# A change to a kernel

A Trainium2 kernel in raw Bass. Each change is traced through the code before it is run; then its result is given, and at the end why.

## The kernel

This version passes the check below. Parts that the changes do not touch are left out, as marked.

~~~python
from contextlib import ExitStack
import numpy as np
import concourse.bass as bass
from concourse import mybir
F32 = mybir.dt.float32
I32 = mybir.dt.int32
BF16 = mybir.dt.bfloat16
ALU = mybir.AluOpType
ACT = mybir.ActivationFunctionType
AX = mybir.AxisListType
P = 128
D = 128
# ... lines 13 to 23 left out
def bc(ap, shape):
    return ap.to_broadcast(shape)
class Plan:
    def __init__(self, nc, ctx, x, src, edge_attr):
# ... lines 28 to 33 left out
        self.NB = -(-self.N // P)
# ... lines 35 to 38 left out
        def sb(name, shape, dt=F32):
            return ctx.enter_context(nc.sbuf_tensor(name, shape, dt))
        def dram(name, shape, dt=F32):
            return nc.dram_tensor(name, shape, dt, kind="Internal").ap()
        NB, TB, NP, TT = self.NB, self.TB, self.NP, self.TT
        self.banks = [ctx.enter_context(nc.psum_tensor(f"bank{b}", [P, 512], F32)) for b in range(8)]
# ... lines 45 to 52 left out
        self.x_sb = sb("x_sb", [P, NB, D])
        self.hn = sb("hn", [P, NB, D])
        self.res = sb("res", [P, NB, D])
# ... lines 56 to 79 left out
def wait(eng, sem, value):
    if isinstance(value, int) and value <= 0:
        return
    eng.wait_ge(sem, value)
# ... lines 84 to 117 left out
    def link(ins):
        count[0] += 1
        ins.then_inc(sem, 1)
        eng.wait_ge(sem, count[0])
    return link
def setup_graph(nc, pl, sems, x, src, dst, edge_weight, node_vec):
    sem = Stage(nc, sems)
    TB, NB = pl.TB, pl.NB
# ... lines 126 to 130 left out
    with ExitStack() as ctx:
        def sb(name, shape, dt=F32):
            return sem.tensor(ctx, name, shape, dt)
# ... lines 134 to 184 left out
        before = sb("before", [P, NB])
# ... lines 186 to 191 left out
        tables, marks, rows = sem("tables_stored"), sem("marks_stored"), sem("rows_stored")
# ... lines 193 to 206 left out
        ps = pl.banks
        with nc.Block() as block:
            @block.sync
            def _(sp):
# ... lines 211 to 234 left out
                sp.dma_start(pl.x_sb[0:pl.N - full * P, full, :], x[full * P:pl.N, :]).then_inc(small_loaded, 16)
                sp.dma_start(pl.node_vec_sb[:, 0:full], node_vec[0:full * P].rearrange("(b p) -> p b", p=P),
                             allow_slow_non_contiguous=True).then_inc(small_loaded, 16)
                sp.dma_start(pl.node_vec_sb[0:pl.N - full * P, full:full + 1],
                             node_vec[full * P:pl.N].rearrange("(p b) -> p b", b=1),
                             allow_slow_non_contiguous=True).then_inc(small_loaded, 16)
# ... lines 241 to 249 left out
                sp.dma_start(pl.row_tab.rearrange("(k p) -> k p", p=P), tile_rows_t[:, :]).then_inc(rows, 16)
                sp.wait_ge(rows, 16)
# ... lines 252 to 259 left out
            def _(pool):
# ... lines 261 to 282 left out
                for half, (lo, hi) in enumerate(halves):
# ... lines 284 to 292 left out
            def _(v):
# ... lines 294 to 297 left out
                v.memset(pl.x_sb[:, pl.N // P:NB, :], 0.0)
# ... lines 299 to 318 left out
                link(v.tensor_scalar(prev_dst[:, :], ps[0][:, 0:TB], -1.0, None, ALU.add))
                link(v.tensor_tensor(prev_dst[:, 1:TB], prev_dst[:, 1:TB], ps[0][:, 64:64 + TB - 1], ALU.add))
# ... lines 321 to 335 left out
                link(v.tensor_copy(prev_lr[:, :], ps[1][:, 0:TB]))
                link(v.tensor_tensor(prev_lr[:, 1:TB], prev_lr[:, 1:TB], ps[1][:, 64:64 + TB - 1], ALU.add))
# ... lines 338 to 342 left out
                link(v.tensor_copy(totals[:, :], ps[2][:, 64:64 + TB]))
                link(v.tensor_tensor_scan(running[:, :], ones_row[:, 0:TB], totals[:, :], 0.0, ALU.mult, ALU.add))
                link(v.tensor_tensor(running[:, :], running[:, :], totals[:, :], ALU.subtract))
                link(v.tensor_tensor(window[:, :], running[:, :], ps[2][:, 0:TB], ALU.add))
# ... lines 347 to 353 left out
                v.tensor_copy(tb_i[:, :], ps[6][:, 256:256 + NB]).then_inc(tb_ready, 1)
                v.tensor_copy(tb_f[:, :], ps[6][:, 256:256 + NB])
                def part_row(row, tile, rank, w):
                    link(v.tensor_scalar(row, tile, 1.0 / G, 0.5 / G - 0.5, ALU.mult, ALU.add))
                    link(v.tensor_scalar(row, row, MAGIC, None, ALU.add))
                    link(v.tensor_scalar(row, row, MAGIC, None, ALU.subtract))
                    link(v.scalar_tensor_tensor(row, row, float(G * P - G), tile, ALU.mult, ALU.add))
                    return v.scalar_tensor_tensor(row, rank, float(G), row, ALU.mult, ALU.add)
# ... lines 362 to 365 left out
                v.tensor_copy(tile_rows_t[:, :], ps[3][0:2 * TB, 0:P]).then_inc(rows_copied, 1)
                for n, out in enumerate((pl.src_col, pl.rank_col, pl.last_col, pl.weight_col)):
                    for half in range(2):
                        v.wait_ge(turned, 2 * n + half + 1)
                        lo, hi = (0, 4) if half == 0 else (4, TB)
                        v.tensor_copy(out[:, lo * P:hi * P], ps[4 + half][:, 0:(hi - lo) * P]).then_inc(turned_used, 1)
# ... lines 372 to 374 left out
                for half, (lo, hi) in enumerate(halves):
                    n, h = hi - lo, slice(lo, hi)
                    v.wait_ge(searched[half], 16 * n)
                    link(v.tensor_tensor(hit[:, h, :], found[:, h, 0:P], bc(node_id[:, h].unsqueeze(2), [P, n, P]), ALU.is_le))
                    link(v.tensor_reduce(cnt[:, h], hit[:, h, :], AX.X, ALU.add))
                    link(v.tensor_scalar(pe_pos[:, h], cnt[:, h], -1.0, None, ALU.add))
                    link(v.tensor_tensor(hit[:, h, :], bc(pl.iota_free[:, :].unsqueeze(1), [P, n, P]),
                                         bc(pe_pos[:, h].unsqueeze(2), [P, n, P]), ALU.is_equal))
# ... lines 383 to 387 left out
                link(v.tensor_copy(row_start[:, :], ps[6][:, 0:NB]))
                link(v.tensor_tensor(row_start[:, 1:NB], row_start[:, 1:NB], ps[6][:, 64:64 + NB - 1], ALU.add))
# ... lines 390 to 404 left out
                link(v.tensor_copy(n_tot[:, :], ps[7][:, 64:64 + NB]))
                link(v.tensor_tensor_scan(n_run[:, :], ones_row[:, 0:NB], n_tot[:, :], 0.0, ALU.mult, ALU.add))
                link(v.tensor_tensor(before[:, :], n_run[:, :], n_tot[:, :], ALU.subtract))
                link(v.tensor_tensor(before[:, :], before[:, :], ps[7][:, 0:NB], ALU.add))
                link(v.tensor_tensor(compact[:, :], node_id[:, :], before[:, :], ALU.subtract))
                link(v.tensor_tensor(compact[:, :], compact[:, :], bc(n_run[:, NB - 1:NB], [P, NB]), ALU.add))
# ... lines 411 to 415 left out
            def _(pe):
                sem.clear_last(pe)
                def shift(bank, vals, n, done):
                    pe.matmul(ps[bank][:, 0:n], shift_m[:, :], vals[:, 0:n], start=True, stop=True)
                    pe.matmul(ps[bank][:, 64:64 + n - 1], corner_m[:, :], vals[:, 0:n - 1], start=True, stop=True
                              ).then_inc(done, 1)
                def prefix(bank, vals, n, done):
                    pe.matmul(ps[bank][:, 0:n], below_m[:, :], vals[:, 0:n], start=True, stop=True)
                    pe.matmul(ps[bank][:, 64:64 + n], ones_m[:, :], vals[:, 0:n], start=True, stop=True
# ... lines 425 to 427 left out
                shift(0, dst_last1, TB, shifted)
                pe.wait_ge(last_ready, 2)
                shift(1, lr_last, TB, shifted)
                pe.wait_ge(starts_ready, 1)
                prefix(2, n_starts, TB, prefix_done)
                for b in range(NB):
                    for g in range(TB):
                        if b == 0:
                            pe.wait_ge(ended_ready, g + 1)
                        ins = pe.matmul(ps[6][:, 256 + b:257 + b], ended[:, g, b * P:(b + 1) * P], ones_b[:, :],
# ... lines 438 to 440 left out
                pe.transpose(ps[3][0:2 * TB, 0:P], tile_rows[:, :], pl.ident[:, :]).then_inc(rows_turned, 1)
                pe.wait_ge(dl_ready, 1)
                for n, tiles in enumerate((src_f, dl[:, :, P:2 * P], last_in_tile, weight)):
                    for half in range(2):
                        wait(pe, turned_used, 2 * n + half - 1)
                        lo, hi = (0, 4) if half == 0 else (4, TB)
                        for g in range(lo, hi):
                            ins = pe.transpose(ps[4 + half][:, (g - lo) * P:(g - lo + 1) * P], tiles[:, g, :],
# ... lines 449 to 451 left out
                shift(6, row_end, NB, end_shifted)
# ... lines 453 to 455 left out
def edge_sweep(nc, pl, sems, kind, H, tab, q_tab, part_tab, last_rows, scale, w):
    sem = Stage(nc, sems)
    TW = tab.shape[1]
# ... lines 459 to 466 left out
    S = SLOTS
    with ExitStack() as ctx:
        def sb(name, shape, dt=F32):
            return sem.tensor(ctx, name, shape, dt)
        rows = [sb(f"rows{u}", [P, G, TW]) for u in range(S)]
# ... lines 472 to 524 left out
        step = sem("score_step")
# ... lines 526 to 551 left out
        with nc.Block() as block:
            @block.sync
            def _(sp):
                window = [sp.alloc_register(sem.name(f"window{t}")) for t in range(G)]
                def load(i, k, u, n):
# ... lines 557 to 568 left out
                    marks = pl.neg_tab[bass.ds(i * G, G), :].unsqueeze(1)
                    sp.dma_start(neg[u][:, :], bc(marks, [G, H, 2 * P])).then_inc(neg_loaded[u], 16)
# ... lines 571 to 616 left out
            def _(pool):
                def gather(i, k, u, n):
# ... lines 619 to 621 left out
                    for t in range(tiles_of(n)):
                        pool.indirect_dma_start(out=rows[u][:, t, :], out_offset=None, in_=tab,
# ... lines 624 to 636 left out
            def _(act):
                def build_hot_t(i, k, u, n):
# ... lines 639 to 641 left out
                    act.activation(gap[:, :], ranks[u][:, :], ACT.Abs, bias=pl.minus_id[:, 0:1]).then_inc(gap_done, 1)
# ... lines 643 to 645 left out
                    act.activation(hot_t[u % 2][:, :], gap[:, :], ACT.Relu, scale=-1.0, bias=pl.one[:, 0:1]
                                   ).then_inc(hot_t_built, 1)
                def exps(i, k, u, n):
# ... lines 649 to 651 left out
                    act.activation(prob[:, :], diff[:, :], ACT.Exp, scale=scale).then_inc(exp_done, 1)
# ... lines 653 to 659 left out
                def slopes(i, k, u, n, h):
# ... lines 661 to 663 left out
                    act.activation(prod[h][:, :, :], q_ps[h][:, :].rearrange("p (t d) -> p t d", t=HALF), ACT.Copy, scale=0.2
# ... lines 665 to 668 left out
                def cosines(i, k, u, n):
# ... lines 670 to 672 left out
                    act.activation(attr[u][:, :, 0:64], ang2[u][:, :, :], ACT.Sin, scale=-1.0, bias=pl.half_pi[:, 0:1]
# ... lines 674 to 789 left out
            def _(v):
                def build_hot(i, k, u, n):
                    if n >= S:
                        wait(v, part_done, NPAIR * (i - S + 1))
                    v.tensor_tensor(hot[u][:, :, :], bc(iota_ps.unsqueeze(1), [P, G, P]),
                                    bc(pl.rank_col[:, bass.ds(i * G, G)].unsqueeze(2), [P, G, P]),
# ... lines 796 to 809 left out
                def stepper(i, done=0):
                    at = [done]
                    def then(ins):
                        at[0] += 1
                        ins.then_inc(step, 1)
                        wait(v, step, i * STEPS + at[0])
                    return then
                def scores_gat(i, k, u, n):
# ... lines 818 to 821 left out
                    v.tensor_tensor(s, q_ps[0][:, 0:G * H].rearrange("p (t h) -> p t h", h=H),
                                    rows[u][:, :, D:D + H], ALU.add).then_inc(q_used, 1)
                    wait(v, q_used, i + 1)
                    v.scalar_tensor_tensor(alpha[:, :, :], s, 0.01, s, ALU.mult, ALU.max).then_inc(alpha_done, 1)
                def sums(i, k, u, n):
                    wait(v, gathered[u], 16 * (G * k + tiles_of(n)))
                    for h in range(2):
                        wait(v, q_done, 2 * i + h + 1)
                        q = q_ps[h][:, :].rearrange("p (t d) -> p t d", t=HALF)
                        v.tensor_tensor(q, q, rows[u][:, h * HALF:(h + 1) * HALF, :], ALU.add).then_inc(summed, 1)
                def scores(i, k, u, n, h):
# ... lines 833 to 840 left out
                    if kind == "tconv":
                        e = e_ps[h][:, :].rearrange("p (t d) -> p t d", t=HALF)
                        kv = rows[u][:, t0:t1, :].rearrange("p t (a d) -> p t a d", a=2)
                        v.tensor_tensor(kv, kv, bc(e.unsqueeze(2), [P, HALF, 2, D]), ALU.add).then_inc(e_used, 1)
                        wait(v, e_used, 2 * i + h + 1)
                    if kind == "gatv2":
# ... lines 847 to 849 left out
                        then(v.tensor_tensor(prod[h][:, :, :], prod[h][:, :, :], bc(att_ps.unsqueeze(1), [P, HALF, D]),
                                             ALU.mult))
                    else:
                        v.tensor_tensor(prod[h][:, :, :], q, rows[u][:, t0:t1, 0:D], ALU.mult).then_inc(q_used, 1)
# ... lines 854 to 856 left out
                def angles(i, k, u, n):
# ... lines 858 to 862 left out
                    then(v.tensor_tensor(rel[:, :], rows[u][:, :, D + H], pl.weight_col[:, bass.ds(i * G, G)], ALU.subtract))
                    then(v.tensor_tensor(ang[:, :, :], bc(rel[:, :].unsqueeze(2), [P, G, 64]),
                                         bc(Wt_ps.unsqueeze(1), [P, G, 64]), ALU.mult))
                    then(v.tensor_tensor(a3, ang[:, :, :], bc(bt_ps.unsqueeze(1), [P, G, 64]), ALU.add))
# ... lines 867 to 873 left out
                def messages(i, k, u, n):
# ... lines 875 to 878 left out
                    vals = rows[u][:, :, TW - D:TW] if kind in ("tconv", "mha") else rows[u][:, :, 0:D]
                    p = prob_ps.rearrange("p (t h) -> p t h", h=H)
                    v.tensor_copy(out[:, :, D:D + H], p).then_inc(msg_done, 1)
                    v.tensor_tensor(out[:, :, 0:D].rearrange("p t (h c) -> p t h c", c=C),
                                    vals.rearrange("p t (h c) -> p t h c", c=C),
                                    bc(p.unsqueeze(3), [P, G, H, C]), ALU.mult).then_inc(msg_done, 1)
                    v.tensor_tensor(out[:, :, D + H:W], max_ps.rearrange("p (t h) -> p t h", h=H),
                                    bc(pl.last_col[:, bass.ds(i * G, G)].unsqueeze(2), [P, G, H]), ALU.mult
# ... lines 887 to 927 left out
def node_stage(nc, pl, sems, merge=None, after=None, vectors=(), norm_input=False, proj=None, pieces=(), out=None,
               ffn=None):
    sem = Stage(nc, sems)
    TB, NB = pl.TB, pl.NB
    NT = TB * P
    edges = [0] + [FIRST_CHUNK + -(-(NB - FIRST_CHUNK) * c // (CHUNKS - 1)) for c in range(CHUNKS)]
    chunks = list(zip(edges, edges[1:]))
    most = max(hi - lo for lo, hi in chunks)
    ps = pl.banks
    HALVES = ((0, 4), (4, TB))
    if merge:
        H, scale, last_rows, (last_got, merges, done_blocks) = merge
# ... lines 940 to 943 left out
    if proj:
        weights, biases, dest, gat = proj
        n_out = len(weights)
        n_cols = sum(d in ("k", "v", "xl", "z") for d in dest)
        TW = D + 16 if gat else D * n_cols
        table = pl.gat_tab if gat else (pl.kv_tab if n_cols == 2 else pl.xl_tab)
        q_tab = pl.er_tab if gat else pl.q_tab
    with ExitStack() as ctx:
        def sb(name, shape, dt=F32):
            return sem.tensor(ctx, name, shape, dt)
        if merge:
# ... lines 955 to 966 left out
            att = pl.hn if after == "ffn" else own[:, :, 0:D]
# ... lines 968 to 971 left out
            own_got = [sem.lasting(f"own_gathered{c}")[0] for c in range(len(chunks))]
# ... lines 973 to 979 left out
        std, rstd, shift = sb("std", [P, NB]), sb("rstd", [P, NB]), sb("shift", [P, NB])
        if after == "ffn":
            W1, b1, W2 = ffn
            PARTS = W1.shape[1] // P
            h = pl.res
            below = sb("below", [P, most, D])
            w1, w2, b1_col = sb("w1", [P, PARTS * P]), sb("w2", [P, PARTS, D]), sb("b1_col", [P, PARTS])
# ... lines 987 to 999 stand in the diff
        if proj:
            wcat = sb("wcat", [P, n_out * D])
            bias = sb("bias", [P, n_out * D])
            ht = [sb(f"ht{u}", [P, P]) for u in range(2)]
            q_rows = sb("q_rows", [P, NB, 8 if gat else D])
            t_rows = sb("t_rows", [P, NB, TW])
            if gat:
                a_l, a_r, prod = sb("a_l", [P, D]), sb("a_r", [P, D]), sb("prod", [P, most, D])
# ... lines 1008 to 1014 left out
            in_ps, out_ps = ps[0:2], ps[2:4] if after == "ffn" else ps[2:8]
            x_in = pl.res if gat else pl.hn
            n_loads = n_out + sum(b is not None for b in biases) + (2 if gat else 0)
            if after == "norm":
                gamma_col, beta_col = sb("gamma_col", [P, 1]), sb("beta_col", [P, 1])
# ... lines 1020 to 1022 left out
            place = {"q": (q_rows, 0), "res": (pl.res, 0), "k": (t_rows, 0), "xl": (t_rows, 0), "z": (t_rows, 0), "v": (t_rows, D)}
            groups = []
            for n, (d, b) in enumerate(zip(dest, biases)):
                t, lo = place[d]
                if groups and groups[-1][2] is t and groups[-1][3] + (groups[-1][1] - groups[-1][0]) == lo:
                    groups[-1][1] += D
                else:
                    groups.append([n * D, (n + 1) * D, t, lo, b is not None or after == "norm"])
        def rows_ready(eng, c):
            if gat:
                eng.wait_ge(terms_ready, c + 1)
            else:
                eng.wait_ge(written, chunks[c][1] * len(groups))
# ... lines 1036 to 1042 stand in the diff
                        to = wcat[:, n * D:(n + 1) * D]
                        if len(wt.shape) == 3:
                            to = to.rearrange("d (h k) -> d h k", h=wt.shape[0])
                            wt = wt.rearrange("h d k -> d h k")
                        sp.dma_start(to, wt).then_inc(loaded, 16)
                    for n, b in enumerate(biases):
                        if b is not None:
                            sp.dma_start(bias[:, n * D:(n + 1) * D], b.partition_broadcast(P)).then_inc(loaded, 16)
# ... lines 1051 to 1053 left out
                if after == "norm":
                    for t, a in ((gamma_col, vectors[1]), (beta_col, vectors[2])):
                        sp.dma_start(t[:, :], a.rearrange("(p a) -> p a", a=1), allow_slow_non_contiguous=True
                                     ).then_inc(cols_loaded, 16)
                if after == "ffn":
                    sp.dma_start(w1[:, :], W1).then_inc(ffn_loaded, 16)
# ... lines 1060 to 1065 stand in the diff
                    sp.wait_ge(firsts_zeroed, 1)
                    for t in range(G):
                        rows_t = rank0[0:full_tiles // G, t, :].rearrange("(g n) w -> n g w", n=P // G)
                        sp.dma_start(first[t:P:G, 0:full_blocks, :], rows_t).then_inc(firsts_loaded, 16)
                    for n in range(rest_groups):
                        sp.dma_start(first[n * G:(n + 1) * G, full_blocks, :], rank0[full_tiles // G + n, :, :]
# ... lines 1072 to 1080 left out
                for c, (lo, hi) in enumerate(chunks):
                    if proj:
# ... lines 1083 to 1085 left out
                    if out is not None:
                        sp.wait_ge(stream_ready, c + 1)
                        full = min(hi, pl.N // P)
                        if full > lo:
                            sp.dma_start(out[lo * P:full * P, :].rearrange("(b p) c -> p b c", p=P), pl.x_sb[:, lo:full, :]
                                         ).then_inc(stream_stored, 16)
                            n_stored += 1
                        if lo <= full < hi and pl.N > full * P:
                            sp.dma_start(out[full * P:pl.N, :], pl.x_sb[0:pl.N - full * P, full, :]).then_inc(stream_stored, 16)
                            n_stored += 1
                if proj:
                    sp.wait_ge(stored, 16 * len(chunks))
                if out is not None:
# ... lines 1099 to 1102 left out
            def _(pool):
                if merge:
                    gather_last(pool, pl, part_tab, last_rows, last_got, done_blocks, TB)
                    pool.wait_ge(firsts_stored, 16 * first_dmas)
                    for c, (lo, hi) in enumerate(chunks):
# ... lines 1108 to 1111 left out
                if proj:
                    for c, (lo, hi) in enumerate(chunks):
# ... lines 1114 to 1123 left out
            def _(pe):
                sem.clear_last(pe)
                if after == "norm":
                    pe.wait_ge(loaded, 16 * n_loads)
                    pe.wait_ge(beta_ready, 1)
                    pe.matmul(ps[7][:, 0:n_out * D], beta_wide[:, :], wcat[:, :], start=True, stop=True).then_inc(beta_done, 1)
                if merge:
                    pe.wait_ge(last_got, 16 * TB * (merges + 1))
                    for lo, hi, n_rows, bank in ((0, D, P, 0), (D, D + H, H, 2), (D + H, W, H, 4)):
                        for half, (a, b) in enumerate(HALVES):
                            for g in range(a, b):
                                ins = pe.transpose(ps[bank + half][0:n_rows, (g - a) * P:(g - a + 1) * P],
# ... lines 1136 to 1139 left out
                    for f, bank in ((keep_e, 0), (take_e, 2)):
                        for half, (a, b) in enumerate(HALVES):
                            pe.matmul(ps[bank + half][:, 0:(b - a) * P], head[0:H, :], f[:, a * P:b * P], start=True,
                                      stop=True).then_inc(spread, 1)
                    pe.wait_ge(carried, 2)
                    for half, (a, b) in enumerate(HALVES):
                        for g in range(a, b):
                            ins = pe.transpose(ps[4 + half][:, (g - a) * P:(g - a + 1) * P], num_run[:, g * P:(g + 1) * P],
                                               pl.ident[:, :])
                        ins.then_inc(back, 1)
                    for g in range(TB):
                        pe.transpose(ps[6][:, 2 * g * H:(2 * g + 1) * H], den_run[:, g * P:(g + 1) * P], pl.ident[0:H, 0:H])
# ... lines 1152 to 1157 stand in the diff
                        pe.wait_ge(weights_ready, 1)
                    def turn(b):
                        pe.wait_ge(block_ready, b + 1)
                        wait(pe, turned_copied, b - 1)
                        pe.transpose(in_ps[b % 2][:, 0:P], x_in[:, b, :], pl.ident[:, :]).then_inc(turned, 1)
                    def multiply(c):
                        lo, hi = chunks[c]
                        turn(lo)
                        for b in range(lo, hi):
                            if b + 1 < hi:
                                turn(b + 1)
                            pe.wait_ge(turned_copied, b + 1)
                            wait(pe, written, (b - len(out_ps) + 1) * len(groups))
# ... lines 1171 to 1176 stand in the diff
                    pe.wait_ge(ffn_copied, b + 1)
                    wait(pe, hidden_used, b - 1)
                    for k in range(PARTS):
# ... lines 1180 to 1205 stand in the diff
                        feed_forward(c)
                    c = step - 2
                    if proj and 0 <= c:
                        multiply(c)
            @block.scalar
            def _(act):
                def tiles():
                    n = 0
                    for to, n_rows, bank in ((num, P, 0), (den, H, 2), (top, H, 4)):
                        for half, (a, b) in enumerate(HALVES):
                            n += 1
                            act.wait_ge(turned_tiles, n)
                            act.activation(to[:, a * P:b * P], ps[bank + half][0:n_rows, 0:(b - a) * P], ACT.Copy
                                           ).then_inc(copied, 1)
                    act.wait_ge(args_ready, 1)
                    act.activation(keep_e[:, :], keep[:, :], ACT.Exp, scale=scale).then_inc(exps_ready, 1)
                    act.activation(take_e[:, :], take[:, :], ACT.Exp, scale=scale).then_inc(exps_ready, 1)
                    act.wait_ge(join_args, 1)
                    act.activation(f_own[:, :, :], d_own[:, :, :], ACT.Exp, scale=scale).then_inc(join_exps, 1)
                    act.activation(f_run[:, :, :], d_run[:, :, :], ACT.Exp, scale=scale).then_inc(join_exps, 1)
                norms = [0]
                def roots(c):
                    lo, hi = chunks[c]
                    norms[0] += 1
                    act.wait_ge(moments_ready, norms[0])
                    act.activation(std[:, lo:hi], moments[:, lo:hi, 1], ACT.Sqrt, bias=pl.eps[:, 0:1]).then_inc(std_ready, 1)
                def elus(c):
                    lo, hi = chunks[c]
                    act.wait_ge(elu_args, c + 1)
                    act.activation(below[:, 0:hi - lo, :], below[:, 0:hi - lo, :], ACT.Exp).then_inc(elu_exps, 1)
                def ffn_copy(b):
                    act.wait_ge(ffn_turned, b + 1)
                    wait(act, hidden_done, b - 1)
                    act.activation(ffn_t[b % 2][:, :], ps[b % 2][:, 0:P], ACT.Copy).then_inc(ffn_copied, 1)
                def ffn_relu(b):
                    act.wait_ge(hidden_done, b + 1)
                    wait(act, ffn_done, b - 1)
                    for k in range(PARTS):
# ... lines 1244 to 1258 stand in the diff
                        if norm_input:
                            act.activation(x_in[:, b, :], pl.x_sb[:, b, :], ACT.Relu, scale=rstd[:, b:b + 1],
                                           bias=shift[:, b:b + 1]).then_inc(block_ready, 1)
                        elif after == "norm":
                            act.activation(x_in[:, b, :], att[:, b, :], ACT.Identity, scale=rstd[:, b:b + 1],
                                           bias=shift[:, b:b + 1]).then_inc(block_ready, 1)
                        else:
                            act.sem_inc(block_ready, 1)
                    lo, hi = chunks[c]
                    put(lo)
                    for b in range(lo, hi):
                        if b + 1 < hi:
                            put(b + 1)
                        act.wait_ge(turned, b + 1)
                        wait(act, multiplied, b - 1)
                        act.activation(ht[b % 2][:, :], in_ps[b % 2][:, 0:P], ACT.Copy).then_inc(turned_copied, 1)
# ... lines 1275 to 1289 stand in the diff
                            inputs(c - 1)
                        if normed and c < len(chunks):
                            roots(c)
            @block.vector
            def _(v):
                link = chain(v, dve)
                def tiles():
# ... lines 1297 to 1309 left out
                    for half, (a, b) in enumerate(HALVES):
                        link(v.tensor_tensor(num[:, a * P:b * P], num[:, a * P:b * P], ps[2 + half][:, 0:(b - a) * P], ALU.mult))
                    a = HALVES[0][1] * P
                    link(v.tensor_tensor_scan(num_run[:, 1:1 + a], ps[0][:, 0:a], num[:, 0:a], 0.0, ALU.mult, ALU.add))
                    v.tensor_tensor_scan(num_run[:, 1 + a:1 + NT], ps[1][:, 0:NT - a], num[:, a:NT], num_run[:, a:a + 1],
# ... lines 1315 to 1317 left out
                    into = ps[6][:, 0:2 * TB * H].rearrange("p (g k h) -> p g k h", k=2, h=H)
                    link(v.tensor_tensor(m_run[:, :, :], into[:, :, 1, :], bc(pl.goes_on_pen[:, :].unsqueeze(2), [P, TB, H]), ALU.add))
# ... lines 1320 to 1326 left out
                    v.tensor_tensor(x, x, bc(f_own[:, :, :].unsqueeze(3), [P, TB, H, C]), ALU.mult)
                    for half, (a, b) in enumerate(HALVES):
                        link(v.tensor_tensor(carry[:, a:b, :].rearrange("p g (h c) -> p g h c", c=C),
                                             ps[4 + half][:, 0:(b - a) * D].rearrange("p (g h c) -> p g h c", h=H, c=C),
                                             bc(f_run[:, a:b, :].unsqueeze(3), [P, b - a, H, C]), ALU.mult))
                    link(v.tensor_tensor(first[:, :, D:D + H], s_own[:, :, :], s_run[:, :, :], ALU.add))
                    v.tensor_tensor(first[:, :, 0:D], first[:, :, 0:D], carry[:, :, :], ALU.add).then_inc(firsts_joined, 1)
                def join(c):
                    lo, hi = chunks[c]
# ... lines 1336 to 1339 left out
                    link(v.tensor_tensor(weight[:, s, :], weight[:, s, :], bc(pl.has_edges[:, s].unsqueeze(2), [P, n, H]), ALU.mult))
                    link(v.tensor_tensor(att[:, s, :].rearrange("p b (h c) -> p b h c", c=C),
                                         own[:, s, 0:D].rearrange("p b (h c) -> p b h c", c=C),
                                         bc(weight[:, s, :].unsqueeze(3), [P, n, H, C]), ALU.mult))
                norms = [0]
                def mean_and_spread(c, x):
                    norms[0] += 1
                    lo, hi = chunks[c]
                    s = slice(lo, hi)
                    for b in range(lo, hi):
                        ins = v.bn_stats(stats[:, b, :], x[:, b, :])
                    link(ins)
# ... lines 1352 to 1358 stand in the diff
                    return v.scalar_tensor_tensor(shift[:, s], moments[:, s, 0], -1.0, rstd[:, s], ALU.mult, ALU.mult)
                def use(c):
                    lo, hi = chunks[c]
                    n, s = hi - lo, slice(lo, hi)
                    if after == "stream":
                        return v.tensor_tensor(pl.x_sb[:, s, :], pl.x_sb[:, s, :], att[:, s, :], ALU.add)
                    if after == "hidden":
# ... lines 1366 to 1372 stand in the diff
                        link(v.tensor_scalar(att[:, s, :], att[:, s, :], 0.0, None, ALU.max))
                        if after == "norm":
                            return mean_and_spread(c, att)
                        link(mean_and_spread(c, att))
                        for b in range(lo, hi):
                            ins = v.tensor_scalar(pl.hn[:, b, :], att[:, b, :], rstd[:, b:b + 1], shift[:, b:b + 1],
                                                  ALU.mult, ALU.add)
                        link(ins)
                        link(v.tensor_tensor(hn, hn, r[1], ALU.mult))
                        return v.tensor_tensor(pl.x_sb[:, s, :], pl.x_sb[:, s, :], hn, ALU.add)
                    flat = "p b d -> p (b d)"
                    af, hf, ef = pl.hn[:, s, :].rearrange(flat), h[:, s, :].rearrange(flat), below[:, 0:n, :].rearrange(flat)
                    v.tensor_scalar(ef, af, 0.0, None, ALU.min).then_inc(elu_args, 1)
# ... lines 1386 to 1404 stand in the diff
                    for b in range(*chunks[c]):
                        v.wait_ge(multiplied, b + 1)
                        for first, last, t, lo, with_bias in groups:
                            got, to = out_ps[b % len(out_ps)][:, first:last], t[:, b, lo:lo + last - first]
                            if with_bias:
                                ins = v.tensor_tensor(to, got, bias[:, first:last], ALU.add)
                            else:
                                ins = v.tensor_copy(to, got)
                            ins.then_inc(written, 1)
                    if gat:
                        lo, hi = chunks[c]
                        n, s = hi - lo, slice(lo, hi)
                        K = gat[0].shape[1]
                        v.wait_ge(written, hi * len(groups))
                        for a, to in ((a_l, t_rows[:, s, D:D + D // K]), (a_r, q_rows[:, s, :])):
                            link(v.tensor_tensor(prod[:, 0:n, :], t_rows[:, s, 0:D], bc(a[:, :].unsqueeze(1), [P, n, D]), ALU.mult))
                            link(v.tensor_reduce(to, prod[:, 0:n, :].rearrange("p b (h k) -> p b h k", k=K), AX.X, ALU.add))
                        v.memset(t_rows[:, s, D + 9:TW], 0.0)
                        v.tensor_copy(t_rows[:, s, D + 8], pl.node_vec_sb[:, s]).then_inc(terms_ready, 1)
                if after == "norm":
                    v.wait_ge(cols_loaded, 32)
                    v.tensor_copy(beta_wide[:, :], bc(beta_col[:, :], [P, P])).then_inc(beta_ready, 1)
                    v.wait_ge(beta_done, 1)
                    v.tensor_copy(bias[:, :], ps[7][:, 0:n_out * D])
# ... lines 1429 to 1452 stand in the diff
                        if merge:
                            join(c)
                            ins = use(c)
                        if norm_input:
                            if ins is not None:
                                link(ins)
                            ins = mean_and_spread(c, pl.x_sb)
                        ins.then_inc(input_ready if proj else stream_ready, 1)
                        if proj and c >= 1 and not normed:
                            products(c - 1)
                    if proj:
                        products(len(chunks) - 1)
        sem.close()
def gnn_kernel(nc, a, out):
    sems = {"sets": ([], []), "left": [], "lasting": {}, "stages": 0}
    with ExitStack() as ctx:
        pl = Plan(nc, ctx, a["x"], a["src"], a["edge_attr_64"])
# ... lines 1470 to 1473 left out
        def sweep(kind, H, tab, q_tab, scale, w):
            return H, scale, last_rows[H], edge_sweep(nc, pl, sems, kind, H, tab, q_tab, pl.part_tab[H], last_rows[H], scale, w)
        setup_graph(nc, pl, sems, a["x"], a["src"], a["dst"], a["edge_weight"], a["node_vec"])
        with ExitStack() as c:
            w = {k: tile(c, "gat_" + k, [P, 64]) for k in ("Wt", "bt")}
            node_stage(nc, pl, sems, norm_input=True,
                       proj=([a["L0_gnn_W_fc"]], [None], ["z"], (a["L0_gnn_a_l"], a["L0_gnn_a_r"])),
                       pieces=[(w["Wt"], a["L1_gnn_Wt"].rearrange("a c -> (a c)")), (w["bt"], a["L1_gnn_bt"])])
            parts = sweep("gat", 8, pl.gat_tab, pl.er_tab, 1.0, w)
        def conv(n):
            w = {k: a[f"L1_gnn_{k}{n}"] for k in ("Wq", "bq", "Wk", "bk", "Wv", "bv", "Wskip", "bskip")}
            return [w["Wq"], w["Wk"], w["Wv"], w["Wskip"]], [w["bq"], w["bk"], w["bv"], w["bskip"]], ["q", "k", "v", "res"], None
        for n in "12":
            with ExitStack() as c:
                We = tile(c, "We" + n, [P, D])
                stage = dict(proj=conv(n), pieces=[(We, a["L1_gnn_We" + n])])
                if n == "1":
                    node_stage(nc, pl, sems, merge=parts, after="ffn", norm_input=True,
                               vectors=[a["L0_gnn_ln_gamma"], a["L0_gnn_ln_beta"], a["L0_gnn_b2"]],
                               ffn=(a["L0_gnn_W1"], a["L0_gnn_b1"], a["L0_gnn_W2"]), **stage)
                else:
                    node_stage(nc, pl, sems, merge=parts, after="hidden", **stage)
                parts = sweep("tconv", 4, pl.kv_tab, pl.q_tab, 32 ** -0.5, {"We": We})
        w = {k: a[f"L2_gnn_{k}"] for k in ("Wq", "bq", "Wk", "bk", "Wv", "bv", "Wr", "br")}
        node_stage(nc, pl, sems, merge=parts, after="stream", norm_input=True,
                   proj=([w["Wq"], w["Wk"], w["Wv"], w["Wr"]], [w["bq"], w["bk"], w["bv"], w["br"]],
                         ["q", "k", "v", "res"], None))
# ... lines 1501 to 1503 left out
        for n in "12":
            with ExitStack() as c:
                v = tile(c, "att" + n, [P, D])
                stage = dict(proj=([a["L3_gnn_Wl" + n], a["L3_gnn_Wr" + n]], [None, None], ["xl", "q"], None),
                             pieces=[(v, a["L3_gnn_att" + n].rearrange("h k -> (h k)"))])
                if n == "1":
                    node_stage(nc, pl, sems, merge=parts, after="stream", norm_input=True, **stage)
                else:
                    node_stage(nc, pl, sems, merge=parts, after="norm", vectors=post("1"), **stage)
                parts = sweep("gatv2", 8, pl.xl_tab, pl.q_tab, 1.0, {"att": v})
        node_stage(nc, pl, sems, merge=parts, after="norm_stream", vectors=post("2"), out=out)
def kernel(**inputs):
# ... lines 1516 to 1521 left out
    for name, value in inputs.items():
# ... lines 1523 to 1528 left out
~~~

## The check

Each version is built for the chip and then run in the instruction-level simulator with its race detector on. The run must end, and the outputs must be finite and agree with the reference within bounds. A version can fail by a data race, a semaphore race, a deadlock, NaN or inf, wrong values, a read of memory that it has not written, or a refusal by the build. The simulator fills memory that was never written with NaN and refuses most reads of bytes that still belong to an earlier tile.

## Change 1, to the kernel above

~~~diff
--- before.py
+++ after.py
@@ -987,13 +987,17 @@
             ffn_t = [sb(f"ffn_t{u}", [P, P]) for u in range(2)]
             hidden = [sb(f"hidden{u}", [P, PARTS, P]) for u in range(2)]
             hidden_ps, ffn_ps = ps[4:6], ps[6:8]
-            ffn_loaded = sem("ffn_loaded")
+            assert most <= 8
+            gamma_col, beta_col = sb("gamma_col", [P, 1]), sb("beta_col", [P, 1])
+            ffn_loaded, b1_folded, ffn_weights = sem("ffn_loaded"), sem("b1_folded"), sem("ffn_weights")
+            ffn_normed = sem("ffn_normed")
             elu_args, elu_exps, ffn_ready = sem("elu_args"), sem("elu_exps"), sem("ffn_ready")
             ffn_turned, ffn_copied = sem("ffn_turned"), sem("ffn_copied")
             hidden_done, hidden_used, ffn_done, ffn_added = sem("hidden_done"), sem("hidden_used"), sem("ffn_done"), sem("ffn_added")
         normed = norm_input or after in ("norm", "norm_stream")
         moments_ready, std_ready = sem("moments_ready"), sem("std_ready")
-        rows = [sb(f"row{n}", [P, D]) for n in range(len(vectors))]
+        row_vectors = vectors[2:] if after == "ffn" else vectors
+        rows = [sb(f"row{n}", [P, D]) for n in range(len(row_vectors))]
         vectors_loaded, pieces_loaded = sem("vectors_loaded"), sem("pieces_loaded")
         dve = sem("dve")
         stream_ready, stream_stored = sem("stream_ready"), sem("stream_stored")
@@ -1036,7 +1040,7 @@
         with nc.Block() as block:
             @block.sync
             def _(sp):
-                for t, a in zip(rows, vectors):
+                for t, a in zip(rows, row_vectors):
                     sp.dma_start(t[:, :], a.partition_broadcast(P)).then_inc(vectors_loaded, 16)
                 if proj:
                     for n, wt in enumerate(weights):
@@ -1060,6 +1064,9 @@
                     sp.dma_start(w2[:, :, :], W2.rearrange("(c p) n -> p c n", p=P)).then_inc(ffn_loaded, 16)
                     sp.dma_start(b1_col[:, :], b1.rearrange("(c p) -> p c", p=P), allow_slow_non_contiguous=True
                                  ).then_inc(ffn_loaded, 16)
+                    for t, a in ((gamma_col, vectors[0]), (beta_col, vectors[1])):
+                        sp.dma_start(t[:, :], a.rearrange("(p a) -> p a", a=1), allow_slow_non_contiguous=True
+                                     ).then_inc(ffn_loaded, 16)
                 for t, a in pieces:
                     sp.dma_start(t[:, :], a if len(a.shape) == 2 else a.partition_broadcast(P)).then_inc(pieces_loaded, 16)
                 if merge:
@@ -1152,6 +1159,11 @@
                         ins = pe.transpose(ps[6][:, (2 * g + 1) * H:(2 * g + 2) * H], top_run[:, g * P:(g + 1) * P],
                                            pl.ident[0:H, 0:H])
                     ins.then_inc(back, 1)
+                if after == "ffn":
+                    pe.wait_ge(ffn_loaded, 16 * 5)
+                    for k in range(PARTS):
+                        ins = pe.matmul(ps[1][:, k:k + 1], w1[:, k * P:(k + 1) * P], beta_col[:, :], start=True, stop=True)
+                    ins.then_inc(b1_folded, 1)
                 if proj:
                     pe.wait_ge(loaded, 16 * n_loads)
                     if after == "norm":
@@ -1171,6 +1183,7 @@
                             pe.matmul(out_ps[b % len(out_ps)][:, 0:n_out * D], ht[b % 2][:, :], wcat[:, :], start=True,
                                       stop=True).then_inc(multiplied, 1)
                 def ffn_turn(b):
+                    pe.wait_ge(ffn_normed, b + 1)
                     wait(pe, ffn_copied, b - 1)
                     pe.transpose(ps[b % 2][:, 0:P], pl.hn[:, b, :], pl.ident[:, :]).then_inc(ffn_turned, 1)
                 def ffn_hidden(b):
@@ -1180,26 +1193,26 @@
                         ins = pe.matmul(hidden_ps[b % 2][:, k * P:(k + 1) * P], w1[:, k * P:(k + 1) * P], ffn_t[b % 2][:, :],
                                         start=True, stop=True)
                     ins.then_inc(hidden_done, 1)
-                def ffn_out(b):
+                def ffn_out(b, slot):
                     pe.wait_ge(hidden_used, b + 1)
-                    wait(pe, ffn_added, b - 1)
+                    to = ffn_ps[slot // 4][:, (slot % 4) * D:(slot % 4 + 1) * D]
                     for k in range(PARTS):
-                        ins = pe.matmul(ffn_ps[b % 2][:, 0:D], hidden[b % 2][:, k, :], w2[:, k, :], start=(k == 0),
-                                        stop=(k == PARTS - 1))
+                        ins = pe.matmul(to, hidden[b % 2][:, k, :], w2[:, k, :], start=(k == 0), stop=(k == PARTS - 1))
                     ins.then_inc(ffn_done, 1)
                 def feed_forward(c):
                     if c == 0:
-                        pe.wait_ge(ffn_loaded, 48)
+                        pe.wait_ge(ffn_weights, 1)
                     lo, hi = chunks[c]
-                    pe.wait_ge(ffn_ready, c + 1)
                     ffn_turn(lo)
                     for b in range(lo, hi):
                         if b + 1 < hi:
                             ffn_turn(b + 1)
                         ffn_hidden(b)
                         if b > lo:
-                            ffn_out(b - 1)
-                    ffn_out(hi - 1)
+                            wait(pe, ffn_added, c)
+                            ffn_out(b - 1, b - 1 - lo)
+                    wait(pe, ffn_added, c)
+                    ffn_out(hi - 1, hi - 1 - lo)
                 for step in range(len(chunks) + 2):
                     c = step - 1
                     if after == "ffn" and 0 <= c < len(chunks):
@@ -1244,15 +1257,29 @@
                         ins = act.activation(hidden[b % 2][:, k, :], hidden_ps[b % 2][:, k * P:(k + 1) * P], ACT.Relu,
                                              bias=b1_col[:, k:k + 1])
                     ins.then_inc(hidden_used, 1)
+                def ffn_norm(b):
+                    act.activation(pl.hn[:, b, :], h[:, b, :], ACT.Identity, scale=rstd[:, b:b + 1], bias=shift[:, b:b + 1]
+                                   ).then_inc(ffn_normed, 1)
                 def feed_forward(c):
+                    act.wait_ge(ffn_ready, c + 1)
+                    lo, hi = chunks[c]
+                    for b in range(lo, lo + 3):
+                        ffn_norm(b)
                     if c == 0:
-                        act.wait_ge(ffn_loaded, 48)
-                    lo, hi = chunks[c]
+                        act.wait_ge(ffn_weights, 1)
+                    else:
+                        roots(c - 1)
                     ffn_copy(lo)
                     for b in range(lo, hi):
+                        if b + 3 < hi:
+                            ffn_norm(b + 3)
                         if b + 1 < hi:
                             ffn_copy(b + 1)
                         ffn_relu(b)
+                        if c + 1 < len(chunks) and b == lo + 1:
+                            elus(c + 1)
+                        if c + 1 < len(chunks) and b == lo + 3:
+                            roots(c + 1)
                 def inputs(c):
                     act.wait_ge(input_ready, c + 1)
                     def put(b):
@@ -1275,15 +1302,14 @@
                 if merge:
                     tiles()
                 if after == "ffn":
-                    for step in range(len(chunks) + 2):
-                        if step < len(chunks):
-                            elus(step)
-                            roots(step)
-                        if 1 <= step <= len(chunks):
-                            feed_forward(step - 1)
-                            roots(step - 1)
-                        if step >= 2:
-                            inputs(step - 2)
+                    elus(0)
+                    roots(0)
+                    for c in range(len(chunks)):
+                        feed_forward(c)
+                        if c >= 1:
+                            inputs(c - 1)
+                    roots(len(chunks) - 1)
+                    inputs(len(chunks) - 1)
                 else:
                     for c in range(len(chunks) + 1):
                         if proj and c >= 1:
@@ -1352,7 +1378,7 @@
                     for b in range(lo, hi):
                         ins = v.bn_aggr(moments[:, b, :], stats[:, b, :])
                     ins.then_inc(moments_ready, 1)
-                    if proj and c >= 1 and after != "ffn":
+                    if proj and c >= 1 and x is not pl.res:
                         products(c - 1)
                     v.wait_ge(std_ready, norms[0])
                     link(v.reciprocal(rstd[:, s], std[:, s]))
@@ -1366,7 +1392,7 @@
                         return v.tensor_tensor(pl.hn[:, s, :], att[:, s, :], pl.res[:, s, :], ALU.add)
                     if after in ("norm", "norm_stream"):
                         if c == 0:
-                            v.wait_ge(vectors_loaded, 16 * len(vectors))
+                            v.wait_ge(vectors_loaded, 16 * len(rows))
                         r = [bc(t[:, :].unsqueeze(1), [P, n, D]) for t in rows]
                         hn = pl.hn[:, s, :]
                         link(v.tensor_tensor(att[:, s, :], att[:, s, :], r[0], ALU.add))
@@ -1386,19 +1412,17 @@
                     link(v.scalar_tensor_tensor(hf, af, 0.0, hf, ALU.max, ALU.add))
                     v.wait_ge(elu_exps, c + 1)
                     link(v.scalar_tensor_tensor(hf, ef, -1.0, hf, ALU.add, ALU.add))
-                    link(mean_and_spread(c, h))
-                    for b in range(lo, hi):
-                        ins = v.tensor_scalar(pl.hn[:, b, :], h[:, b, :], rstd[:, b:b + 1], shift[:, b:b + 1], ALU.mult, ALU.add)
-                    link(ins)
-                    link(v.tensor_tensor(pl.hn[:, s, :], pl.hn[:, s, :], bc(rows[0][:, :].unsqueeze(1), [P, n, D]), ALU.mult))
-                    return v.tensor_tensor(pl.hn[:, s, :], pl.hn[:, s, :], bc(rows[1][:, :].unsqueeze(1), [P, n, D]), ALU.add)
+                    return mean_and_spread(c, h)
                 def feed_forward(c):
                     lo, hi = chunks[c]
                     link(v.tensor_tensor(pl.x_sb[:, lo:hi, :], pl.x_sb[:, lo:hi, :], h[:, lo:hi, :], ALU.add))
-                    for b in range(lo, hi):
-                        v.wait_ge(ffn_done, b + 1)
-                        v.tensor_tensor(pl.x_sb[:, b, :], pl.x_sb[:, b, :], ffn_ps[b % 2][:, 0:D], ALU.add).then_inc(ffn_added, 1)
-                    v.wait_ge(ffn_added, hi)
+                    v.wait_ge(ffn_done, hi)
+                    for n, b in enumerate(range(lo, hi, 4)):
+                        e = min(b + 4, hi)
+                        ins = v.tensor_tensor(pl.x_sb[:, b:e, :], pl.x_sb[:, b:e, :],
+                                              ffn_ps[n][:, 0:(e - b) * D].rearrange("p (b d) -> p b d", d=D), ALU.add)
+                    ins.then_inc(ffn_added, 1)
+                    v.wait_ge(ffn_added, c + 1)
                 def products(c):
                     if c == 0:
                         v.wait_ge(loaded, 16 * n_loads)
@@ -1429,24 +1453,26 @@
                     v.tensor_scalar(wcat[:, :], wcat[:, :], gamma_col[:, 0:1], None, ALU.mult).then_inc(weights_ready, 1)
                     v.wait_ge(weights_ready, 1)
                 if after == "norm_stream":
-                    v.wait_ge(vectors_loaded, 16 * len(vectors))
+                    v.wait_ge(vectors_loaded, 16 * len(rows))
                     link(v.tensor_tensor(pl.x_sb[:, :, :], pl.x_sb[:, :, :], bc(rows[2][:, :].unsqueeze(1), [P, NB, D]), ALU.add))
                 if after == "stream":
                     link(v.tensor_tensor(pl.x_sb[:, :, :], pl.x_sb[:, :, :], pl.res[:, :, :], ALU.add))
                 if merge:
                     tiles()
                 if after == "ffn":
-                    v.wait_ge(vectors_loaded, 16 * len(vectors))
-                    link(v.tensor_tensor(pl.x_sb[:, :, :], pl.x_sb[:, :, :], bc(rows[2][:, :].unsqueeze(1), [P, NB, D]), ALU.add))
-                    for step in range(len(chunks) + 2):
+                    v.wait_ge(vectors_loaded, 16 * len(rows))
+                    link(v.tensor_tensor(pl.x_sb[:, :, :], pl.x_sb[:, :, :], bc(rows[0][:, :].unsqueeze(1), [P, NB, D]), ALU.add))
+                    v.wait_ge(b1_folded, 1)
+                    link(v.tensor_tensor(b1_col[:, :], b1_col[:, :], ps[1][:, 0:PARTS], ALU.add))
+                    v.tensor_scalar(w1[:, :], w1[:, :], gamma_col[:, 0:1], None, ALU.mult).then_inc(ffn_weights, 1)
+                    for step in range(len(chunks) + 1):
                         if step < len(chunks):
                             join(step)
                             use(step).then_inc(ffn_ready, 1)
-                        if 1 <= step <= len(chunks):
+                        if step >= 1:
                             feed_forward(step - 1)
                             mean_and_spread(step - 1, pl.x_sb).then_inc(input_ready, 1)
-                        if step >= 2:
-                            products(step - 2)
+                    products(len(chunks) - 1)
                 else:
                     for c in range(len(chunks)):
                         ins = None
~~~

### Trace

1. Hunks in order.
 - Allocations: `assert most <= 8`; new `gamma_col`, `beta_col` [P,1]; new semaphores `b1_folded`, `ffn_weights`, `ffn_normed`; `rows` shrinks to `vectors[2:]` for "ffn".
 - Sync: loads `row_vectors`; two more DMAs on `ffn_loaded`.
 - PE: folds beta through `w1` into `ps[1][:, k:k+1]`; `ffn_turn` waits `ffn_normed`; `ffn_out` takes a slot in banks 6 and 7; `ffn_added` now counts chunks.
 - ACT: `ffn_norm` writes `pl.hn`; `elus(c+1)` and `roots(c+1)` move inside `feed_forward(c)`; the driver loop is reordered.
 - DVE: `products` condition becomes `x is not pl.res`; `use` ends at `mean_and_spread(c, h)`; adds are done per four blocks; `b1_col` and `w1` are altered in place; the step loop is shortened.

2. `ffn_loaded` count. The DMAs are w1, w2, b1_col, gamma_col and beta_col: 5 × 16 = 80, and PE waits `16 * 5`. Both old waits for 48 are replaced. Only the full total is waited on; the Trainium skill's DMA page warns that, with two DMAs in flight on one semaphore, a smaller count can be met before the first has landed. `vectors_loaded` gets one DMA for "ffn", and the wait is `16 * len(rows)` = 16. `rows[0]` is now `vectors[2]`, the b2 row. In the other kinds `row_vectors = vectors`, so those counts are unchanged.

3. Beta fold. Is bank 1 free? The DVE scan reads `ps[1]` for `num_run`, and PE passes `pe.wait_ge(carried, 2)` before its back transposes; the fold follows those. Line 1314, which would show that scan's increment, is left out; the printed transposes read `num_run` after this wait. Each fold matmul is `start=True` on its own column. The clear touches bits and not data, so earlier columns survive. The product is w1_k.T @ beta, [P,1], which matches the layout of `b1_col[:, k]`.

4. In-place weights. DVE waits `b1_folded`, set by the last fold matmul. Matmuls complete in program order by the Trainium skill's TensorE page, so every read of the raw `w1` is over. DVE adds `ps[1][:, 0:PARTS]` into `b1_col` under `link`, then scales `w1` by `gamma_col` per partition, which is the input dimension d. That operation raises `ffn_weights`. PE waits it before any transpose into `ps[1]` that follows the fold and before `ffn_hidden`; ACT waits it before using `b1_col`. The DMA landings reach DVE through PE's wait for 80. The algebra gives W1ᵀ(γx̂+β)+b1, as before. These accesses are ordered.

5. Order of `norms`. DVE calls h0, h1, x0, h2, x1, h3, ..., h(C-1), x(C-2), x(C-1). ACT calls `roots(0)`; in ff(0) `roots(1)`; in ff(1) `roots(0)` then `roots(2)`; in ff(2) `roots(1)` then `roots(3)`; in the last ff `roots(C-2)`; then `roots(C-1)`. The nth calls name the same chunk, with moments 1, 2, 3, 4, 5 alike. No mismatch.

6. First trips for deadlock. DVE use(0) needs `elus(0)`, `roots(0)`: both precede ACT's ff(0). DVE use(1) waits `elu_exps` 2. ACT gives it in ff(0) at `b == lo + 1`, after `ffn_relu(1)`, which needs PE hidden(1) only. At b=2 the relu needs `ffn_done` 1: PE `ffn_out(0, 0)` waits `ffn_added, 0`, which returns at once. `roots(1)` follows at b=3. DVE then waits `ffn_done` at hi and does x0, met by `roots(0)` at the head of ff(1), whose `ffn_ready` 2 is already given.

7. Middle trip, c=1 to 2. PE `ffn_out` in chunk 1 waits `ffn_added` 1, raised before x0. DVE use(2) is met by `elus(2)` and `roots(2)` within ff(1). DVE ff(1) raises `ffn_added` 2, then x1 increments moments (5) and enters `products(0)`. ACT runs `inputs(0)`, with `input_ready` 1 given after x0; PE runs multiply(0) after its ff(1). DVE writes `written` as PE asks. ACT then enters ff(2), where `ffn_ready` 3 is given, and `roots(1)` meets moments 5. No cycle.

8. Last trip. ACT does ff(C-1), `inputs(C-2)`, `roots(C-1)`, `inputs(C-1)`. DVE does ff(C-1), moments, `products(C-2)`, the std wait, `input_ready` C, `products(C-1)`. PE does ff(C-1), multiply(C-2), multiply(C-1). Each product is issued once.

9. Short chunks. `range(lo, lo + 3)` needs at least three blocks, and `b == lo + 3` needs four in every chunk but the last. With three, `roots(c+1)` would be skipped and DVE would wait for ever. `FIRST_CHUNK`, `CHUNKS` and N are left out. `assert most <= 8` bounds only the top. This stays open.

10. `ffn_normed` count. A chunk of n≥3 blocks gets 3 + (n−3) increments, in block order, so PE's `b + 1` is exact globally. In ff the transpose for lo+3 needs a norm issued at trip b=lo, before ACT waits for that transpose.

11. PSUM slots. Slot 0..7 gives bank 6 + slot//4, columns (slot%4)·128, ending at 512. A later slot's first matmul clears the bank's bits, but the earlier slot's PARTS matmuls have all been issued, so no open group loses its sum. DVE reads only after `wait_ge(ffn_done, hi)`. PE's next chunk writes banks 6 and 7 only after `ffn_added, c`, raised by the last of at most two adds on a strict FIFO queue. PE's concurrent multiply writes banks 0 to 3. Each add has one PSUM input and equal [P, e−b, 128] shapes.

12. Does `ffn_norm` race on `hn`, `h`, `rstd` or `shift`? DVE's linked reads and writes end before the `shift` write that raises `ffn_ready`, which ACT waits. DVE's x(c) overwrites `rstd` and `shift` for chunk c after `ffn_done` hi, which depends on every `ffn_norm` of the chunk through PE. `inputs(c)` rewrites `hn` after `input_ready`, later than all its transposes. `products` rewrites `pl.res` for the chunk after the same chain. Closed.

13. Banks 0 and 1 are shared by `ffn_turn` and `turn`. PE waits `ffn_copied` for each block before hidden and `turned_copied` before each multiply, so neither overwrites uncopied data across chunks.

14. `x is not pl.res`: `h = pl.res` is the same object, so h calls skip products; `pl.x_sb` and `att` calls keep them. SBUF falls by two 512-byte rows against two small columns.

15. Forecast: a pass. The riskiest new access is the in-place scaling of `w1`, closed by `v.wait_ge(b1_folded, 1)` and `pe.wait_ge(ffn_weights, 1)`. The remaining danger is a deadlock if a non-final chunk has fewer than four blocks, which the printed lines do not show.

Verdict before the run: it passes the check (chance of passing: 80 in 100).

### Result

The version passed the check. It also gave the right result on a Trainium2 chip.

## Why change 1 passed

A near version deadlocked:

~~~text
DeadlockException: Deadlock detected!
simulate(): machine quiescent with 12 timeline(s) still parked — deadlock:
  Core 0: DVE waits for an instruction of its own.
  Core 0: DVE is stuck at I-22625 (TensorTensor, kernel.py:1464): stage_semaphore_0_28 (Sem187) is 16 and must be >= 48. DVE I-41698 (TensorTensor, kernel.py:1434) would add 1, but comes 2050 instructions after this wait, on the same engine; 249 more instructions would add to it.
[cut]
~~~

From that version to this one:

~~~diff
--- before.py
+++ after.py
@@ -1393,5 +1393,5 @@
                     if after in ("norm", "norm_stream"):
                         if c == 0:
-                            v.wait_ge(vectors_loaded, 16 * len(vectors))
+                            v.wait_ge(vectors_loaded, 16 * len(rows))
                         r = [bc(t[:, :].unsqueeze(1), [P, n, D]) for t in rows]
                         hn = pl.hn[:, s, :]
@@ -1454,5 +1454,5 @@
                     v.wait_ge(weights_ready, 1)
                 if after == "norm_stream":
-                    v.wait_ge(vectors_loaded, 16 * len(vectors))
+                    v.wait_ge(vectors_loaded, 16 * len(rows))
                     link(v.tensor_tensor(pl.x_sb[:, :, :], pl.x_sb[:, :, :], bc(rows[2][:, :].unsqueeze(1), [P, NB, D]), ALU.add))
                 if after == "stream":
@@ -1461,5 +1461,5 @@
                     tiles()
                 if after == "ffn":
-                    v.wait_ge(vectors_loaded, 16 * len(vectors))
+                    v.wait_ge(vectors_loaded, 16 * len(rows))
                     link(v.tensor_tensor(pl.x_sb[:, :, :], pl.x_sb[:, :, :], bc(rows[0][:, :].unsqueeze(1), [P, NB, D]), ALU.add))
                     v.wait_ge(b1_folded, 1)
~~~

The easiest break was the count on `vectors_loaded`. For "ffn" the change loads only `row_vectors = vectors[2:]`, and `for t, a in zip(rows, row_vectors):` issues one DMA of 16. The call passes three vectors, so the old wait `16 * len(vectors)` asks for 48.

`v.wait_ge(vectors_loaded, 16 * len(rows))` in the "ffn" branch asks for 16, exactly what the one DMA gives. The gamma and beta loads now count on `ffn_loaded`, where PE waits `16 * 5` for five DMAs.

The near version kept `16 * len(vectors)`. Its message has DVE stuck at a TensorTensor whose semaphore "is 16 and must be >= 48". Its line 1464 is the `pl.x_sb` add of the b2 row, right after the "ffn" wait; the message prints only a pool name for the semaphore, but that wait is on `vectors_loaded`, and the repair alters only waits on it. The later DVE increment it names stands behind the stuck wait and cannot help.

In the passing kernel `rows` had one entry per vector, so three DMAs gave 48 and the old wait was met. The rule, that a wait may ask for no more than the increments that can reach it, is shown by the code and the message.

The trace in hindsight. One detail is false: step 3 says that line 1314 is left out, but line 1314 is the printed scan call on `ps[1]`; what is left out is its continuation, in lines 1315 to 1317. Step 2 decided it on the point that the near version broke: it counts one DMA on `vectors_loaded` and a wait of 16 from `len(rows)`. Steps 5 to 8 close the other deadlock risk by matching the order of `norms` on DVE and ACT, and steps 3, 4 and 11 order banks 1, 6 and 7. The last step named the scaling of `w1` as riskiest; it is ordered as stated. Step 3 rested partly on a left-out line, the increment of `carried`. Step 9 left the chunk lengths open, since `FIRST_CHUNK`, `CHUNKS` and the node count are not printed; the run settles that, as a non-final chunk of three blocks would skip `roots(c+1)` and hang.

To carry over. When a change shortens a list of loads that share a completion semaphore, recount each wait on it against the DMAs still issued in that branch, and find the semaphore on which the moved loads are now counted.
